# A change to a kernel

A Trainium2 kernel in raw Bass. Each change is traced through the code before it is run; then its result is given, and at the end why.

## The inputs

From the reference program:

~~~python
kernel_name = 'mk_decoder_postln_d1_seqx_r8_d5aff5'
~~~

The reference program's inputs, by name, type and shape:

~~~text
x: float32 [64, 64, 256]
ctx_2048: float32 [64, 64, 256]
mask_1xSxS2_ff0: float32 [1, 64, 64]
L0_attn_qkv: float32 [256, 768]
L0_attn_o_proj: float32 [256, 256]
L0_attn_gamma: float32 [256]
L0_attn_beta: float32 [256]
L0_xattn_Wq: float32 [256, 2048]
L0_xattn_bq: float32 [2048]
L0_xattn_Wk: float32 [256, 512]
L0_xattn_bk: float32 [512]
L0_xattn_Wv: float32 [256, 512]
L0_xattn_bv: float32 [512]
L0_xattn_Wo: float32 [2048, 256]
L0_xattn_qn_w: float32 [128]
L0_xattn_kn_w: float32 [128]
L0_ffn_gate_w: float32 [64, 256]
L0_ffn_gu_w: float32 [64, 128, 256]
L0_ffn_dp_w: float32 [64, 256, 64]
L0_ffn_sh_gate_w: float32 [64, 256]
L0_ffn_sh_up_w: float32 [64, 256]
L0_ffn_sh_down_w: float32 [256, 64]
L0_ffn_sh_gate1_w: float32 [1, 256]
~~~

## The kernel

This version passes the check below. Parts that the changes do not touch are left out, as marked.

~~~python
from collections import namedtuple
from contextlib import ExitStack
import concourse.bass as bass
from concourse import mybir
F32 = mybir.dt.float32
F32R = mybir.dt.float32r
BF16 = mybir.dt.bfloat16
I32 = mybir.dt.int32
U32 = mybir.dt.uint32
ALU = mybir.AluOpType
ACT = mybir.ActivationFunctionType
AX = mybir.AxisListType
P = 128
B, S, D = 64, 64, 256
C = D // P
N = B * S
TILES = N // P
HEADS, KV, HD = 16, 4, 128
PAIRS = HEADS // 2
QW, KW = HEADS * HD, KV * HD
EXPERTS, INNER, TOP_K = 64, 64, 8
# ... lines 22 to 24 left out
XW = 272
# ... lines 26 to 47 left out
HI, LO = 0, 1
PASSES = ((HI, HI), (LO, HI), (HI, LO))
def decoder(nc, x, ctx, mask, qkv, o_proj, gamma, beta, wq, bq, wk, bk, wv, bv, wo, qn_w, kn_w, router, gate_up,
# ... lines 51 to 61 left out
    count = kept.enter_context(nc.sbuf_tensor("count", [P, EXPERTS], F32))
    jump = kept.enter_context(nc.sbuf_tensor("jump", [P, EXPERTS], F32))
    w8 = kept.enter_context(nc.sbuf_tensor("w8", [P, TILES, TOP_K], F32))
    weights = {name: kept.enter_context(nc.semaphore(name)) for name in ("gu_in", "dp_in", "tables_in")}
    scattered = [kept.enter_context(nc.semaphore(f"scattered{n}")) for n in range(2)]
    xrow = [kept.enter_context(nc.sbuf_tensor(f"xrow{n}", [P, XW], F32)) for n in range(2)]
# ... lines 68 to 74 left out
    attention_phase(nc, attention, x, ctx, mask, qkv, o_proj, gamma, beta, wq, bq, wk, bk, wv, bv, wo, qn_w, kn_w,
                    router, x1_d, slot_d, row_d, meta_d, place_d, first_d, bound_d, count, jump, gate_up, down, gu, dp,
                    places, rows, slot_of, weights, scattered, xrow)
# ... lines 78 to 81 left out
    expert_phase(nc, expert, combine, out, slot_d, row_d, meta_d, y_d, shared_d, place_d, first_d, bound_d, count, jump, w8, gu, dp,
                 places, rows, slot_of, weights, scattered, down)
    kept.close()
Tile = namedtuple("Tile", "n slot uses")
def wait_alone(eng, signal, count, held):
    eng.wait_ge(signal, count)
# ... lines 88 to 97 left out
ctx_loaded ctx_hi ctx_lo k_projected v2_projected k_biased v2_copied v2_biased k_squared k_sumsq k_var k_rstd
k_normed k_transposed kt_copied q_projected q_biased q_squared q_sumsq q_var q_rstd q_normed_a q_normed_b q_transposed
qt_copied scored cross_masked cross_max cross_shifted cross_exp cross_sum cross_recip cross_probs cross_pt
cross_pt_copied cross_out ot_hi ot_lo cross_proj h2_done h2_stats h2_moments h2_var h2_rstd x2_normed x2_transposed
x2t_copied routed logits_copied top8 top_removed top_mask top_bias route_exp shared_exp route_kept route_sum
# ... lines 103 to 106 left out
token_named ranked placed counted slots_kept slots_sorted meta_stored row_stored0 row_stored1
""".split()
def attention_phase(nc, sig, x, ctx, mask, qkv, o_proj, gamma, beta, wq, bq, wk, bk, wv, bv, wo, qn_w, kn_w, router,
                    x1_d, slot_d, row_d, meta_d, place_d, first_d, bound_d, count, jump, gate_up, down, gu, dp,
                    places, rows, slot_of, weights, scattered, xrow):
    with ExitStack() as stack:
        def sb(name, shape, dt=F32):
            return stack.enter_context(nc.sbuf_tensor(name, shape, dt))
        wq_w = [sb(f"wq_w{n}", [P, C, QW], F32R) for n in (HI, LO)]
        wkv_w = [sb(f"wkv_w{n}", [P, C, 2 * KW], F32R) for n in (HI, LO)]
# ... lines 117 to 120 left out
        q_work = sb("q_work", [P, 2 * QW])
        bq_b = sb("bq_b", [P, QW])
        bkv_b = sb("bkv_b", [P, 2 * KW])
# ... lines 124 to 132 left out
        x1t = [sb(f"x1t{n}", [P, C, P], F32R) for n in (HI, LO)]
        ctx_in = sb("ctx_in", [P, C, P])
        ctxt = [sb(f"ctxt{n}", [P, C, P], F32R) for n in (HI, LO)]
        k2 = sb("k2", [P, KV, HD])
        v2_new = sb("v2_new", [P, KW])
        k2s = sb("k2s", [P, KV, HD])
        with nc.sbuf_tensor("wo_stage", [P, HEADS * D], F32) as wo_stage:
# ... lines 140 to 142 left out
        router_w = sb("router_w", [P, C, EXPERTS + 1])
# ... lines 144 to 171 left out
        q2 = q_work[:, 0:QW].rearrange("p (h d) -> p h d", d=HD)
        q2s = q_work[:, QW:2 * QW].rearrange("p (h d) -> p h d", d=HD)
# ... lines 174 to 176 left out
        kv_stage = stage_b[:, 0:C * 2 * KW]
        qkv_stage = stage_b[:, C * 2 * KW:C * (2 * KW + 3 * D)]
# ... lines 179 to 190 left out
        x2t = sb("x2t", [P, C, P])
        logits = sb("logits", [P, EXPERTS + 1])
        top = sb("top", [P, TOP_K])
        rest = sb("rest", [P, EXPERTS])
        chosen = sb("chosen", [P, EXPERTS], BF16)
        ranks = sb("ranks", [P, EXPERTS])
        before = sb("before", [P, P], BF16)
        ones = sb("ones", [P, P], BF16)
        starts = sb("starts", [P, EXPERTS])
        ends = sb("ends", [P, EXPERTS])
        beyond = sb("beyond", [P, EXPERTS])
        extra = sb("extra", [P, EXPERTS])
        pages = sb("pages", [P, EXPERTS])
        pages_i = [sb(f"pages_i{n}", [P, EXPERTS], I32) for n in range(2)]
        scan = [sb(f"page_scan{n}", [P, 2 * EXPERTS]) for n in range(2)]
        top_neg = sb("top_neg", [P, 1])
        rexp = sb("rexp", [P, EXPERTS])
        rkept = sb("rkept", [P, EXPERTS])
        rsum = sb("rsum", [P, 1])
        rrec = sb("rrec", [P, 1])
        meta = sb("meta", [P, 2 * EXPERTS])
        which = sb("which", [P, 3])
        bounds = sb("bounds", [P, 3, 3])
        whole_small = sb("whole_small", [P, 2, 3, 2], I32)
        sh_e = sb("sh_e", [P, 1])
        sh_p = sb("sh_p", [P, 1])
        def bank(name, n):
# ... lines 218 to 223 stand in the diff
            if tile is not None:
                stage(tile.n, *which)
        def at_slot(tile, stage, *which):
            if tile is not None:
                stage(tile, *which)
        def flat(a):
            return a.rearrange("p a b -> p (a b)")
        half = HEADS // 2
        SMALL = 9
        LAG = 5
        FIRST = LAG + 1
        TABLES = 8
        def pipeline(eng, step, until=TILES, ahead=None, middle=None):
            def peeled(i):
                step(*(Tile(i - k, (i - k) % 2, (i - k) // 2) if 0 <= i - k < TILES else None
                       for k in range(LAG + 1)))
            for i in range(FIRST):
                if ahead:
# ... lines 242 to 253 left out
            for i in range(until, TILES + LAG):
# ... lines 255 to 257 left out
        def _(sp):
# ... lines 259 to 274 left out
            def store_row(tile):
                t, slot, uses = tile
# ... lines 277 to 280 left out
                sp.dma_start(row_d[bass.ts(t, P), :], xrow[slot][:, :])\
                    .then_inc(sig[f"row_stored{slot}"], 16)
# ... lines 283 to 286 left out
            def load_down():
                sp.wait_ge(sig["qk_projected"], TILES)
                sp.wait_ge(sig["v_projected"], TILES)
                sp.wait_ge(sig["q_projected"], 4 * TILES)
                sp.wait_ge(sig["k_projected"], TILES)
                sp.wait_ge(sig["v2_projected"], TILES)
# ... lines 293 to 304 left out
            def load_most_gate_up():
                sp.wait_ge(sig["q_transposed"], 2 * TILES)
                sp.wait_ge(sig["k_transposed"], TILES)
                sp.wait_ge(sig["v2_biased"], TILES)
                load_gate_up(0, 8)
            def load_last_gate_up():
                sp.wait_ge(sig["cross_proj"], TILES)
                load_gate_up(8, GROUPS)
            def more(t):
                return t is not None and not (isinstance(t, int) and t + 1 >= TILES)
# ... lines 315 to 317 left out
            def clear(t):
                if isinstance(t, int) and t < FAR_FROM:
# ... lines 320 to 322 left out
                elif pages_left:
# ... lines 324 to 329 left out
            def step(a, b, c, d, e, f):
# ... lines 331 to 338 left out
                if c is not None and isinstance(c.n, int) and c.n == TILES - 1:
                    load_down()
                if d is not None and isinstance(d.n, int) and d.n == TILES - 1:
                    load_most_gate_up()
                if e is not None and isinstance(e.n, int) and e.n == TILES - 1:
# ... lines 344 to 351 left out
            sp.dma_start(kv_parts[:, :, 0:KW], split3(wk)).then_inc(sig["wkv_loaded"], 16)
            sp.dma_start(kv_parts[:, :, KW:2 * KW], split3(wv)).then_inc(sig["wkv_loaded"], 16)
            sp.dma_start(ctx_in[:, :, :], ctx[:, :, 0:P]).then_inc(sig["ctx_loaded"], 16)
            def ahead(i):
                if i == 1:
                    sp.dma_start(q_work[:, :].rearrange("p (c n) -> p c n", c=C), split3(wq))\
# ... lines 358 to 361 left out
            pipeline(sp, step, TILES - 2, ahead, middle=all_pages_sent)
# ... lines 363 to 374 left out
            sp.wait_ge(sig["meta_stored"], 16 * TILES)
            for slot in range(2):
                sp.wait_ge(sig[f"row_stored{slot}"], 16 * (TILES // 2))
        @block.gpsimd
        def _(pool):
            nc.gpsimd.memset(minus_half[:, :], -0.5).then_inc(sig["constants"], 1)
            for slot in range(2):
                nc.gpsimd.memset(xrow[slot][:, :], 0.0).then_inc(sig["rows_cleared"], 1)
            nc.gpsimd.memset(zeros[:, :], 0.0).then_inc(sig["rows_cleared"], 1)
            nc.gpsimd.memset(ones[:, :], 1.0).then_inc(sig["tables_made"], 1)
            nc.gpsimd.memset(p1t[:, :], 1.0).then_inc(sig["order_made"], 1)
            nc.gpsimd.iota(count[:, :], [[REGION, EXPERTS]], base=1, channel_multiplier=0,
# ... lines 387 to 394 left out
            for slot in range(2):
                nc.gpsimd.iota(xrow[slot][:, TOK:TOK + 1], [[0, 1]], base=COLS * P * (slot - 2), channel_multiplier=COLS,
# ... lines 397 to 403 left out
            nc.gpsimd.tensor_copy(before[:, :], p1t[:, :]).then_inc(sig["tables_made"], 1)
# ... lines 405 to 418 left out
            def ahead(i):
                if i == 1:
                    pool.wait_ge(sig["wkv_hi"], 1)
                    nc.gpsimd.tensor_tensor(flat(wkv_w[LO][:, :, :]), kv_stage,
                                            flat(wkv_w[HI][:, :, :]).bitcast(F32), ALU.subtract)\
# ... lines 424 to 433 left out
            def scale_x(t):
# ... lines 435 to 437 left out
                nc.gpsimd.tensor_tensor(x_n[:, :], x_g[:, :], beta_b[:, :], ALU.add).then_inc(sig["x_normed"], 1)
# ... lines 439 to 443 left out
            def square_keys(t):
                pool.wait_ge(sig["k_biased"], t + 1)
                nc.gpsimd.tensor_tensor(k2s[:, :, :], k2[:, :, :], k2[:, :, :], ALU.mult).then_inc(sig["k_squared"], 1)
# ... lines 447 to 451 left out
            def scale_keys(t):
                pool.wait_ge(sig["k_rstd"], t + 1)
                nc.gpsimd.tensor_tensor(k2s[:, :, :], k2[:, :, :], k2_rs[:, :].unsqueeze(2).to_broadcast([P, KV, HD]),
                                        ALU.mult).then_inc(sig["k_normed"], 1)
            def bias_values(t):
                if isinstance(t, int) and t == 0:
                    pool.wait_ge(sig["small_loaded"], 16 * SMALL)
                pool.wait_ge(sig["v2_copied"], t + 1)
                pool.wait_ge(sig["cross_out"], 2 * t)
                nc.gpsimd.tensor_tensor(flat(v2[:, :, :]), v2_new[:, :], bkv_b[:, KW:2 * KW], ALU.add)\
                    .then_inc(sig["v2_biased"], 1)
            def scatter(tile, k):
                t, slot, uses = tile
                if k == 0:
                    if isinstance(t, int) and t == 0:
# ... lines 467 to 469 left out
                nc.gpsimd.indirect_dma_start(
                    out=slot_d[:, :],
                    out_offset=bass.IndirectOffsetOnAxis(ap=xrow[slot][:, SLOT8 + k:SLOT8 + k + 1].bitcast(U32), axis=0),
                    in_=xrow[slot][:, :], in_offset=None, bounds_check=SLOT_ROWS - 1, oob_is_err=False)\
                    .then_inc(scattered[slot], 16)
# ... lines 475 to 494 left out
        def _(pe):
            def transpose_in(target, source):
                for c in range(C):
                    last = nc.tensor.transpose(target[:, c * P:(c + 1) * P], source[:, c * P:(c + 1) * P],
                                               identity[:, :])
                return last
            def product(target, left, right):
                for n, (a, b) in enumerate(PASSES):
                    for c in range(C):
                        last = nc.tensor.matmul(target, left[a][:, c, :], right(b, c), start=(n == 0 and c == 0),
                                                stop=(n == len(PASSES) - 1 and c == C - 1))
                return last
# ... lines 507 to 510 left out
            def self_project(t):
                if isinstance(t, int) and t == 0:
                    pe.wait_ge(sig["qkv_lo"], 1)
                pe.wait_ge(sig["xn_lo"], t + 1)
                product(bank_a[:, 1, :], xnt, lambda b, c: qkv_w[b][:, c, 0:2 * D]).then_inc(sig["qk_projected"], 1)
                product(bank_a[:, 0, 0:D], xnt, lambda b, c: qkv_w[b][:, c, 2 * D:3 * D])\
                    .then_inc(sig["v_projected"], 1)
            def self_transpose(t):
                pe.wait_ge(sig["qk_copied"], t + 1)
                pe.wait_ge(sig["v_copied"], t + 1)
                for c in range(2 * C):
                    last = nc.tensor.transpose(bank_a[:, 0, c * P:(c + 1) * P], qk[:, c * P:(c + 1) * P],
                                               identity[:, :])
                last.then_inc(sig["qk_transposed"], 1)
            def self_score(t):
                pe.wait_ge(sig["qkt_copied"], t + 1)
                for c in range(C):
                    last = nc.tensor.matmul(bank_a[:, 1, 0:P], qkt[:, c, :], qkt[:, C + c, :], start=(c == 0),
                                            stop=(c == C - 1))
                last.then_inc(sig["self_scored"], 1)
            def self_probs_transpose(t):
                pe.wait_ge(sig["self_probs"], t + 1)
                pe.wait_ge(sig["x1_lo"], t)
                nc.tensor.transpose(bank_b[:, 0, 0:P], p1n[:, :], identity[:, :]).then_inc(sig["self_pt"], 1)
            def self_attend(t):
                pe.wait_ge(sig["self_pt_copied"], t + 1)
                for c in range(C):
                    last = nc.tensor.matmul(bank_b[:, 0, c * P:(c + 1) * P], v[:, c * P:(c + 1) * P], p1t[:, :],
                                            start=True, stop=True)
                last.then_inc(sig["self_out"], 1)
            def self_output(t):
                if isinstance(t, int) and t == 0:
                    pe.wait_ge(sig["small_loaded"], 16 * SMALL)
                pe.wait_ge(sig["self_ot"], t + 1)
                for c in range(C):
                    last = nc.tensor.matmul(bank_b[:, 0, 0:D], o1t[:, c, :], o_w[:, c, :], start=(c == 0),
                                            stop=(c == C - 1))
                last.then_inc(sig["self_proj"], 1)
            def x1_transpose(t):
                pe.wait_ge(sig["x1_normed"], t + 1)
                transpose_in(bank_b[:, 0, :], x1).then_inc(sig["x1_transposed"], 1)
            def query_project(t, g):
                if isinstance(t, int) and t == 0 and g == 0:
                    pe.wait_ge(sig["wq_lo"], 1)
                if g == 0:
# ... lines 556 to 588 stand in the diff
                last.then_inc(sig["k_transposed"], 1)
            def cross_score(t):
                pe.wait_ge(sig["kt_copied"], t + 1)
                pe.wait_ge(sig["qt_copied"], 2 * t + 2)
                for n in range(2):
                    for p in range(PAIRS):
                        last = nc.tensor.matmul(bank_c[:, n, p * S:(p + 1) * S],
                                                q2t[:, n, 2 * p:2 * p + 2, :].rearrange("p h s -> p (h s)"),
                                                k2t[:, p // 2, n * S:(n + 1) * S], start=True, stop=True)
                    last.then_inc(sig["scored"], 1)
            def cross_probs_transpose(t):
                pe.wait_ge(sig["cross_probs"], t + 1)
                pe.wait_ge(sig["h2_done"], t)
                for p in range(PAIRS):
                    last = nc.tensor.transpose(bank_d[:, p // 4, (p % 4) * P:(p % 4 + 1) * P],
                                               s2[:, p, :, :].rearrange("p a b -> p (a b)"), identity[:, :])
                last.then_inc(sig["cross_pt"], 1)
            def cross_attend(t, m):
                if m:
                    pe.wait_ge(sig["ot_lo"], 4 * t + 2)
                else:
                    pe.wait_ge(sig["cross_pt_copied"], t + 1)
                    pe.wait_ge(sig["v2_biased"], t + 1)
                for g in range(2 * m, 2 * m + 2):
                    for n in range(2):
                        last = nc.tensor.matmul(bank_d[:, n, (g % 2) * 256:(g % 2 + 1) * 256],
                                                v2[n * S:(n + 1) * S, g, :], p2t[n * S:(n + 1) * S, 2 * g:2 * g + 2, :],
                                                start=True, stop=True)
                last.then_inc(sig["cross_out"], 1)
            def cross_output(t):
                if isinstance(t, int) and t == 0:
                    pe.wait_ge(sig["wo_lo"], 1)
                pe.wait_ge(sig["ot_lo"], 4 * t + 4)
                for n, (a, b) in enumerate(PASSES):
                    for h in range(HEADS):
                        last = nc.tensor.matmul(bank_d[:, 0, 0:D], o2t[a][:, h, :], wo_w[b][:, h, :],
                                                start=(n == 0 and h == 0),
                                                stop=(n == len(PASSES) - 1 and h == HEADS - 1))
                last.then_inc(sig["cross_proj"], 1)
            def x2_transpose(tile):
# ... lines 629 to 639 stand in the diff
                if isinstance(t, int) and t == 0:
# ... lines 641 to 648 stand in the diff
                at(d, query_transpose, 0)
                at_slot(f, x2_transpose)
                at(b, self_project)
                at(f, route_score)
                at(c, self_output)
                at(b, self_transpose)
                at(d, key_transpose)
                at(d, query_transpose, 1)
                at(b, self_score)
                at(f, rank)
                at(e, cross_attend, 1)
                at(d, cross_score)
                at(c, x1_transpose)
                at(a, x_transpose)
                at(e, cross_output)
                at(c, query_project, 0)
                at(c, query_project, 1)
                at(c, query_project, 2)
                at(c, query_project, 3)
# ... lines 668 to 670 left out
                at(c, value_project)
# ... lines 672 to 675 left out
        def _(act):
            def copy(done, target, source, start, count):
                act.wait_ge(sig[start], count)
                nc.scalar.activation(target, source, ACT.Copy).then_inc(sig[done], 1)
            def self_exp(t):
# ... lines 681 to 683 left out
                if isinstance(t, int) and t == 0:
                    copy("wq_hi", flat(wq_w[HI][:, :, :]), q_work[:, :], "wq_loaded", 16)
            def square_queries(t, g):
                act.wait_ge(sig["q_biased"], 4 * t + g + 1)
                nc.scalar.activation(q2s[:, 4 * g:4 * g + 4, :], q2[:, 4 * g:4 * g + 4, :], ACT.Square)\
                    .then_inc(sig["q_squared"], 1)
            def x_high(t):
                copy("xn_hi", flat(xnt[HI][:, :, :]), bank_a[:, 0, 0:D], "xn_transposed", t + 1)
                if isinstance(t, int) and t == 0:
                    copy("wkv_hi", flat(wkv_w[HI][:, :, :]), kv_stage, "wkv_loaded", 32)
            def copy_qk(t):
                copy("qk_copied", qk[:, :], bank_a[:, 1, :], "qk_projected", t + 1)
            def copy_v(t):
                copy("v_copied", v[:, :], bank_a[:, 0, 0:D], "v_projected", t + 1)
            def copy_qkt(t):
                copy("qkt_copied", flat(qkt[:, :, :]), bank_a[:, 0, :], "qk_transposed", t + 1)
            def copy_self_probs(t):
                copy("self_pt_copied", p1t[:, :], bank_b[:, 0, 0:P], "self_pt", t + 1)
            def copy_self_out(t):
                copy("self_ot", flat(o1t[:, :, :]), bank_b[:, 0, 0:D], "self_out", t + 1)
            def x1_high(t):
                copy("x1_hi", flat(x1t[HI][:, :, :]), bank_b[:, 0, 0:D], "x1_transposed", t + 1)
            def ctx_high(t):
                act.wait_ge(sig["v2_projected"], t)
# ... lines 708 to 721 stand in the diff
                act.wait_ge(sig["k_transposed"], t + 1)
                nc.scalar.activation(flat(k2t[:, :, :]), bank_e[:, 0, :], ACT.Copy, scale=key_scale[:, :])\
                    .then_inc(sig["kt_copied"], 1)
            def copy_queries(t, n):
                copy("qt_copied", q2t[:, :, n * half:(n + 1) * half, :].rearrange("p b h s -> p h b s"),
                     flat(bank_c[:, :, :]).rearrange("p (h b s) -> p h b s", b=2, s=S), "q_transposed", 2 * t + n + 1)
            def cross_exp(t):
                act.wait_ge(sig["cross_shifted"], t + 1)
                rows = s2[:, :, :, :].rearrange("p a b c -> p (a b c)")
                nc.scalar.activation(rows, rows, ACT.Exp).then_inc(sig["cross_exp"], 1)
            def cross_out_high(t, m):
                if isinstance(t, int) and t == 0 and m == 0:
                    act.wait_ge(sig["wo_lo"], 1)
                for n in range(2):
                    copy("ot_hi", o2t[HI][:, m * half:(m + 1) * half, n * S:(n + 1) * S],
                         bank_d[:, n, :].rearrange("p (h s) -> p h s", s=S), "cross_out", 2 * t + m + 1)
            def route_exp(t):
                act.wait_ge(sig["top_bias"], t + 1)
                nc.scalar.activation(rexp[:, :], logits[:, 0:EXPERTS], ACT.Exp, bias=top_neg[:, :])\
                    .then_inc(sig["route_exp"], 1)
                nc.scalar.activation(sh_e[:, :], logits[:, EXPERTS:EXPERTS + 1], ACT.Exp, scale=-1.0)\
# ... lines 743 to 767 left out
            copy("qkv_hi", flat(qkv_w[HI][:, :, :]), qkv_stage, "qkv_loaded", 16)
            for part, source in ((bq_b[:, :], bq), (bkv_b[:, 0:KW], bk), (bkv_b[:, KW:2 * KW], bv)):
# ... lines 770 to 775 left out
            act.dma_start(router_w[:, :, :], split3(router)).then_inc(sig["small_loaded"], 16)
            pipeline(act, step)
        @block.vector
        def _(dve):
            def low(done, target, source, high, ready, count):
                dve.wait_ge(sig[ready], count)
# ... lines 782 to 795 left out
            def x_norm(t):
                normalise("x_hat", x_hat[:, :], x_in, x_mv, x_rs, "x", t + 1)
                if isinstance(t, int) and t == 0:
                    low("qkv_lo", flat(qkv_w[LO][:, :, :]), qkv_stage, flat(qkv_w[HI][:, :, :]), "qkv_hi", 1)
            def x_low(t):
                low("xn_lo", flat(xnt[LO][:, :, :]), bank_a[:, 0, 0:D], flat(xnt[HI][:, :, :]), "xn_hi", t + 1)
            def self_mask(t):
                dve.wait_ge(sig["self_scored"], t + 1)
                nc.vector.tensor_tensor(s1[:, :], bank_a[:, 1, 0:P], causal[:, :], ALU.add)\
# ... lines 805 to 809 left out
            def self_normalise(t):
                dve.wait_ge(sig["self_exp"], t + 1)
                nc.vector.reciprocal(p1_rec[:, :], p1_sum[:, :]).then_inc(sig["self_recip"], 1)
                dve.wait_ge(sig["self_recip"], t + 1)
                nc.vector.tensor_scalar_mul(p1n[:, :], p1[:, :], p1_rec[:, :]).then_inc(sig["self_probs"], 1)
                if isinstance(t, int) and t == 0:
                    low("wq_lo", flat(wq_w[LO][:, :, :]), q_work[:, :], flat(wq_w[HI][:, :, :]), "wq_hi", 1)
            def x1_add(t):
                dve.wait_ge(sig["self_proj"], t + 1)
                dve.wait_ge(sig["x_res_loaded"], 16 * t + 16)
                nc.vector.scalar_tensor_tensor(h1[:, :], x_res[:, :], 2.0, bank_b[:, 0, 0:D], ALU.mult, ALU.add)\
                    .then_inc(sig["h1_done"], 1)
                dve.wait_ge(sig["h1_done"], t + 1)
                moments(h1, h1_stat, h1_mv, h1_ve, "h1", t + 1)
            def x1_norm(t):
                dve.wait_ge(sig["x1_stored"], 16 * t)
                normalise("x1_normed", x1[:, :], h1, h1_mv, h1_rs, "h1", t + 1)
            def x1_low(t):
                low("x1_lo", flat(x1t[LO][:, :, :]), bank_b[:, 0, 0:D], flat(x1t[HI][:, :, :]), "x1_hi", t + 1)
            def ctx_low(t):
# ... lines 830 to 836 stand in the diff
                dve.wait_ge(sig[name + "_sumsq"], n1)
                nc.vector.tensor_scalar(ve, ss, 1.0 / HD, RMS_EPS, ALU.mult, ALU.add)\
                    .then_inc(sig[name + "_var"], 1)
            def key_square(t):
                dve.wait_ge(sig["k_squared"], t + 1)
                mean_square(k2s[:, :, :], k2_ss[:, :], k2_ve[:, :], "k", t + 1)
                if isinstance(t, int) and t == 0:
# ... lines 844 to 850 stand in the diff
                dve.wait_ge(sig["q_squared"], 4 * t + 2 * n + 2)
                mean_square(q2s[:, heads, :], q2_ss[:, heads], q2_ve[:, heads], "q", 2 * t + n + 1)
            def query_norm(t):
                dve.wait_ge(sig["q_rstd"], 2 * t + 1)
                nc.vector.tensor_tensor(q2s[:, 0:half, :], q2[:, 0:half, :],
                                        q2_rs[:, 0:half].unsqueeze(2).to_broadcast([P, half, HD]), ALU.mult)\
                    .then_inc(sig["q_normed_a"], 1)
            def cross_mask(t, n):
                dve.wait_ge(sig["scored"], 2 * t + n + 1)
                nc.vector.tensor_tensor(s2[:, :, n, :], bank_c[:, n, :].rearrange("p (a e) -> p a e", e=S),
                                        mask_t[:, :].unsqueeze(1).to_broadcast([P, PAIRS, S]), ALU.add)\
                    .then_inc(sig["cross_masked"], 1)
            rows = s2[:, :, :, :].rearrange("p a b c -> p (a b) c")
            def cross_max(t):
                dve.wait_ge(sig["cross_masked"], 2 * t + 2)
                nc.vector.reduce_max(s2_max[:, :], rows, AX.X).then_inc(sig["cross_max"], 1)
            def cross_shift(t):
                dve.wait_ge(sig["cross_max"], t + 1)
                nc.vector.tensor_tensor(rows, rows, s2_max[:, :].unsqueeze(2).to_broadcast([P, HEADS, S]),
                                        ALU.subtract).then_inc(sig["cross_shifted"], 1)
            def cross_sum(t):
                dve.wait_ge(sig["cross_exp"], t + 1)
                nc.vector.tensor_reduce(s2_sum[:, :], rows, AX.X, ALU.add).then_inc(sig["cross_sum"], 1)
# ... lines 874 to 881 left out
                    low("ot_lo", o2t[LO][:, m * half:(m + 1) * half, n * S:(n + 1) * S],
                        bank_d[:, n, :].rearrange("p (h s) -> p h s", s=S),
                        o2t[HI][:, m * half:(m + 1) * half, n * S:(n + 1) * S], "ot_hi", 4 * t + 2 * m + n + 1)
            def x2_add(t):
                dve.wait_ge(sig["cross_proj"], t + 1)
                dve.wait_ge(sig["x1_res_loaded"], 16 * t + 16)
                nc.vector.tensor_tensor(h2[:, :], x1_res[:, :], bank_d[:, 0, 0:D], ALU.add).then_inc(sig["h2_done"], 1)
                dve.wait_ge(sig["h2_done"], t + 1)
                moments(h2, h2_stat, h2_mv, h2_ve, "h2", t + 1)
            def x2_norm(tile):
                t, slot, uses = tile
                if isinstance(t, int) and t < 2:
                    dve.wait_ge(sig["rows_numbered"], 2)
                else:
                    dve.wait_ge(scattered[slot], 16 * TOP_K * uses)
                    dve.wait_ge(sig[f"row_stored{slot}"], 16 * uses)
                normalise("x2_normed", xrow[slot][:, 0:D], h2, h2_mv, h2_rs, "h2", t + 1)
                token = xrow[slot][:, TOK:TOK + 1]
                nc.vector.tensor_scalar_add(token, token, float(2 * COLS * P)).then_inc(sig["token_named"], 1)
# ... lines 901 to 907 stand in the diff
                nc.vector.tensor_scalar_mul(top_neg[:, :], top[:, 0:1], -1.0).then_inc(sig["top_bias"], 1)
                nc.vector.match_replace(rest[:, :], top[:, :], logits[:, 0:EXPERTS], REMOVED)\
                    .then_inc(sig["top_removed"], 1)
                dve.wait_ge(sig["top_removed"], n1)
                nc.vector.tensor_tensor(chosen[:, :], rest[:, :], logits[:, 0:EXPERTS], ALU.not_equal)\
                    .then_inc(sig["top_mask"], 1)
            def route_weigh(tile):
                t, slot, uses = tile
                n1 = t + 1
                dve.wait_ge(sig["top_mask"], n1)
                dve.wait_ge(sig["route_exp"], n1)
                nc.vector.tensor_tensor(rkept[:, :], rexp[:, :], chosen[:, :], ALU.mult).then_inc(sig["route_kept"], 1)
                dve.wait_ge(sig["shared_exp"], n1)
                nc.vector.tensor_scalar_add(sh_p[:, :], sh_e[:, :], 1.0).then_inc(sig["shared_plus"], 1)
                dve.wait_ge(sig["route_kept"], n1)
                nc.vector.tensor_reduce(rsum[:, :], rkept[:, :], AX.X, ALU.add).then_inc(sig["route_sum"], 1)
                dve.wait_ge(sig["shared_plus"], n1)
                nc.vector.reciprocal(xrow[slot][:, GATE:GATE + 1], sh_p[:, :]).then_inc(sig["shared_gate"], 1)
# ... lines 926 to 931 left out
            def mid_way():
                half_way.append(True)
                dve.wait_ge(sig["counted"], MIDDLE)
                nc.vector.tensor_tensor(pages[:, :], count[:, :], starts[:, :], ALU.subtract)\
                    .then_inc(sig["mid_step"], 1)
                dve.wait_ge(sig["mid_step"], 1)
                nc.vector.tensor_scalar(pages_i[0][:, :], pages[:, :], float(P - 1 - NEAR), 0.0, ALU.add, ALU.max)\
# ... lines 939 to 945 left out
                for k in range(6):
                    dve.wait_ge(sig["mid_step"], 5 + k)
                    old, new, d = scan[k % 2], scan[1 - k % 2], 1 << k
                    nc.vector.tensor_tensor(new[:, EXPERTS:], old[:, EXPERTS:], old[:, EXPERTS - d:2 * EXPERTS - d],
                                            ALU.add).then_inc(sig["mid_step"], 1)
                dve.wait_ge(sig["mid_step"], 11)
                nc.vector.tensor_tensor(pages[:, :], scan[0][:, EXPERTS:], pages[:, :], ALU.subtract)\
                    .then_inc(sig["mid_step"], 1)
                dve.wait_ge(sig["mid_step"], 12)
                nc.vector.tensor_scalar(extra[:, :], pages[:, :], float(P), float(FAR_ROW), ALU.mult, ALU.add)\
                    .then_inc(sig["mid_step"], 1)
                dve.wait_ge(sig["mid_step"], 13)
                nc.vector.tensor_tensor(jump[:, :], extra[:, :], ends[:, :], ALU.subtract).then_inc(sig["mid_step"], 1)
                dve.wait_ge(sig["mid_step"], 14)
            def place(tile):
                t, slot, uses = tile
                n1 = t + 1
                if isinstance(t, int) and t == 0:
                    dve.wait_ge(sig["tables_made"], TABLES)
# ... lines 965 to 973 stand in the diff
                    n2 = t + (1 - MIDDLE)
                    nc.vector.tensor_tensor(beyond[:, :], ranks[:, :], ends[:, :], ALU.is_ge)                        .then_inc(sig["beyond_found"], 1)
                    dve.wait_ge(sig["beyond_found"], n2)
                    nc.vector.tensor_tensor(extra[:, :], beyond[:, :], jump[:, :], ALU.mult)                        .then_inc(sig["beyond_moved"], 1)
                    dve.wait_ge(sig["beyond_moved"], n2)
                    nc.vector.tensor_tensor(ranks[:, :], ranks[:, :], extra[:, :], ALU.add).then_inc(sig["moved"], 1)
                    dve.wait_ge(sig["moved"], n2)
                nc.vector.tensor_tensor(meta[:, 0:EXPERTS], ranks[:, :], chosen[:, :], ALU.mult)\
                    .then_inc(sig["slots_kept"], 1)
                wait_alone(dve, sig["slots_kept"], n1, sig["dve_held"])
                nc.vector.max(xrow[slot][:, SLOT8:SLOT8 + TOP_K].bitcast(U32), meta[:, 0:EXPERTS])\
                    .then_inc(sig["slots_sorted"], 1)
            scratch = stage_b[:, 0:16 * EXPERTS].rearrange("p (n e) -> p n e", e=EXPERTS)
            counts, tiles, opened = (scratch[:, n, :] for n in range(3))
            junk = scratch[:, 3:11, :]
            small = stage_b[:, 16 * EXPERTS:16 * EXPERTS + 96].rearrange("p (n c) -> p n c", c=3)
            expert, pair, group, by_pair, by_group, earlier, n_to, n_before, depth, jump_to, jump_before, jumped, moved, held, \
                far, over, back, skipped, row, start, short, first, base_row, scaled = (small[:, n, :] for n in range(24))
            rowi, place_of = (whole_small[:, n, :, :] for n in range(2))
            cum = scan[0][:, EXPERTS:]
            def table_counts():
                dve.wait_ge(sig["counted"], TILES)
                nc.vector.tensor_tensor(counts, count[:, :], starts[:, :], ALU.subtract)\
# ... lines 997 to 1007 left out
            def table_scan(k):
# ... lines 1009 to 1011 left out
                nc.vector.tensor_tensor(new[:, EXPERTS:], old[:, EXPERTS:], old[:, EXPERTS - d:2 * EXPERTS - d],
                                        ALU.add).then_inc(sig["counted_up"], 1)
# ... lines 1014 to 1016 left out
            def table_find(c):
# ... lines 1018 to 1021 left out
                nc.vector.tensor_scalar(junk[:, 0, :], cum, i, None, ALU.is_le, ALU.add, accum_out=expert[:, c:c + 1])\
                    .then_inc(sig["found"], 1)
                nc.vector.tensor_scalar(junk[:, 1, 0:EXPERTS // 2], scan[0][:, EXPERTS + 1::2], i, None, ALU.is_le,
                                        ALU.add, accum_out=pair[:, c:c + 1]).then_inc(sig["found"], 1)
                nc.vector.tensor_scalar(junk[:, 7, 0:EXPERTS // 6], scan[0][:, EXPERTS + 5::6], i, None, ALU.is_le,
                                        ALU.add, accum_out=group[:, c:c + 1]).then_inc(sig["found"], 1)
# ... lines 1028 to 1031 left out
            def table_depth():
# ... lines 1033 to 1037 left out
                nc.vector.tensor_scalar(start, expert, float(REGION), 1.0, ALU.mult, ALU.add)\
# ... lines 1039 to 1048 left out
                nc.vector.tensor_tensor(by_group, by_group, by_pair, ALU.add)\
                    .then_inc(sig["row_found"], 1)
                dve.wait_ge(sig["row_found"], 3)
                nc.vector.scalar_tensor_tensor(rowi[:, :, 1], expert, float(INNER * GROUP), by_group,
                                               ALU.mult, ALU.add).then_inc(sig["depth"], 1)
            def table_rows():
# ... lines 1055 to 1057 left out
                nc.vector.scalar_tensor_tensor(over, depth, -float(P), held, ALU.mult, ALU.add)\
                    .then_inc(sig["depth"], 1)
                nc.vector.scalar_tensor_tensor(place_of[:, :, 0], pair, 512.0 - 2 * INNER, scaled,
                                               ALU.mult, ALU.add).then_inc(sig["depth"], 1)
                dve.wait_ge(sig["depth"], 10)
                nc.vector.tensor_scalar(short, over, -float(P), 0.0, ALU.add, ALU.min)\
# ... lines 1064 to 1066 left out
            def table_starts():
# ... lines 1068 to 1070 left out
                nc.vector.scalar_tensor_tensor(bounds[:, 1, :], skipped, -float(P), held, ALU.mult, ALU.add)\
                    .then_inc(sig["depth"], 1)
                nc.vector.tensor_tensor(base_row, start, moved, ALU.add).then_inc(sig["depth"], 1)
                dve.wait_ge(sig["depth"], 16)
                nc.vector.scalar_tensor_tensor(row, depth, float(P), back, ALU.mult, ALU.add)\
# ... lines 1076 to 1081 left out
                nc.vector.tensor_tensor(rowi[:, :, 0], first, base_row, ALU.add).then_inc(sig["depth"], 1)
                nc.vector.tensor_tensor(bounds[:, 0, :], first, base_row, ALU.add).then_inc(sig["depth"], 1)
# ... lines 1084 to 1115 left out
            def ahead(i):
                if i == 0:
                    dve.wait_ge(sig["causal_made"], 1)
                elif i == 2:
# ... lines 1120 to 1149 left out
def expert_phase(nc, sig, end, out, slot_d, row_d, meta_d, y_d, shared_d, place_d, first_d, bound_d, count, jump, w8, gu, dp,
                 places, rows, slot_of, weights, scattered, down):
    with ExitStack() as stack:
        def sb(name, shape, dt=F32):
            return stack.enter_context(nc.sbuf_tensor(name, shape, dt))
# ... lines 1155 to 1182 left out
        slots = sb("slots", [P, TILES, TOP_K], U32)
        slots_f = slots[:, :, :].bitcast(F32)
        metas = sb("metas", [P, TILES // 2, 2 * EXPERTS])
        shared_kept = sb("shared_kept", [P, 2 * KEPT, D])
        w_match = sb("w_match", [P, TOP_K, EXPERTS])
        def bank(name, n):
            return stack.enter_context(nc.psum_tensor(name, [P, n, 512], F32))
# ... lines 1190 to 1198 left out
        META_STEPS, META_TILES = (4, 16, 60, 88), TILES // 4
# ... lines 1200 to 1221 left out
        def _(sp):
# ... lines 1223 to 1255 left out
            def load(s):
# ... lines 1257 to 1259 left out
                if number(s) == 0:
                    sp.wait_ge(weights["tables_in"], 48)
                    for slot in range(2):
                        sp.wait_ge(scattered[slot], 16 * TOP_K * (TILES // 2))
# ... lines 1264 to 1295 left out
            for t in range(TILES):
                load_results(t)
        @block.gpsimd
        def _(pool):
# ... lines 1300 to 1329 left out
            for t in range(TILES):
                root(t)
        @block.tensor
        def _(pe):
# ... lines 1334 to 1409 left out
            for t in range(TILES):
                gather(t)
        @block.scalar
        def _(act):
# ... lines 1414 to 1449 left out
            act.wait_ge(sig["w_summed"], TILES)
            for t in range(TILES + 3):
                if t < TILES:
# ... lines 1453 to 1455 left out
            for n in range(4):
                act.wait_ge(end[f"out_stored{n}"], 16 * (TILES // 4))
        @block.vector
        def _(dve):
            def table_slots():
                dve.wait_ge(sig["numbered"], 2)
                dve.wait_ge(weights["tables_in"], 48)
                nc.vector.tensor_scalar(slot_of[:, 0, :], slot_of[:, 0, :], part[:, :], None, ALU.add)\
# ... lines 1464 to 1486 left out
            def name_row(s):
                n = number(s)
                dve.wait_ge(sig["row_matched"], 2 * n + 2)
                nc.vector.tensor_tensor(named[n % 2][:, :], matched[n % 2][:, :], x_in[s % 8][:, :, TOK], ALU.add)\
# ... lines 1491 to 1508 left out
            def copy_y(s):
# ... lines 1510 to 1517 left out
                for j in range(2):
                    last = nc.vector.scalar_tensor_tensor(home[:, j, :], bank_y[:, j, 0:D],
                                                          x_in[s % 8][:, j, GATE:GATE + 1], x_in[s % 8][:, j, 0:D],
                                                          ALU.mult, ALU.add)
                last.then_inc(sig["y_copied"], 1)
            def find_weights(n):
# ... lines 1524 to 1536 left out
                elif stage == 1:
# ... lines 1538 to 1541 left out
                else:
                    dve.wait_ge(sig["w_kept"], t + 1)
                    nc.vector.tensor_reduce(w8[:, t, :], w_match[:, :, :], AX.X, ALU.add).then_inc(sig["w_summed"], 1)
            for s in range(STEPS + 3):
# ... lines 1546 to 1559 left out
                if now and 0 <= n < 3 * TILES:
                    find_weights(n)
            def chain(t, k):
# ... lines 1563 to 1568 left out
                nc.vector.scalar_tensor_tensor(total[t % 4][:, :], results[t % LOADS][:, k, :], w8[:, t, k:k + 1],
                                               total[t % 4][:, :] if k else bank_s[:, t % 4, 0:D], ALU.mult, ALU.add)\
# ... lines 1571 to 1586 left out
            dve.wait_ge(sig["w_summed"], TILES)
            for t in range(TILES + 2):
                for k in range(BY_DVE):
                    if t < TILES:
                        chain(t, k)
                    if 0 <= t - 1 < TILES:
                        if k == 0:
                            stats(t - 1)
                        elif k == 1:
                            moments(t - 1)
                        elif k == 2:
                            spread(t - 1)
                    if k == 2 and 0 <= t - 2 < TILES:
# ... lines 1600 to 1635 left out
~~~

## The check

Each version is built for the chip and then run in the instruction-level simulator with its race detector on. The run must end, and the outputs must be finite and agree with the reference within bounds. A version can fail by a data race, a semaphore race, a deadlock, NaN or inf, wrong values, a read of memory that it has not written, or a refusal by the build. The simulator fills memory that was never written with NaN and refuses most reads of bytes that still belong to an earlier tile.

## Change 1, to the kernel above

~~~diff
--- before.py
+++ after.py
@@ -218,6 +218,8 @@
             return stack.enter_context(nc.psum_tensor(name, [P, n, 512], F32))
         bank_a, bank_b, bank_c, bank_d, bank_e = bank("bank_a", 2), bank("bank_b", 1), bank("bank_c", 2), \
             bank("bank_d", 2), bank("bank_e", 1)
+        bank_r = bank_e[:, 0, 0:D]
+        turns = [bank_c[:, 0, :], bank_c[:, 1, :], bank_e[:, 0, :]]
         def split3(w):
             return w.rearrange("(c p) n -> p c n", p=P)
         def at(tile, stage, *which):
@@ -556,33 +558,39 @@
                     pe.wait_ge(sig["x1_lo"], t + 1)
                 if g < 2:
                     pe.wait_ge(sig["cross_masked"], 2 * t)
+                elif g == 2:
+                    pe.wait_ge(sig["kt_copied"], t)
+                    if not (isinstance(t, int) and t < 3):
+                        pe.wait_ge(sig["counted"], t - 2)
                 else:
-                    pe.wait_ge(sig["q_biased"], 4 * t + g - 1)
-                product(bank_c[:, g % 2, :], x1t, lambda b, c: wq_w[b][:, c, g * 512:(g + 1) * 512])\
+                    pe.wait_ge(sig["q_biased"], 4 * t + 1)
+                product(turns[g % 3], x1t, lambda b, c: wq_w[b][:, c, g * 512:(g + 1) * 512])\
                     .then_inc(sig["q_projected"], 1)
             def key_project(t):
                 if isinstance(t, int) and t == 0:
                     pe.wait_ge(sig["wkv_lo"], 1)
                 pe.wait_ge(sig["ctx_lo"], t + 1)
+                pe.wait_ge(sig["q_biased"], 4 * t + 2)
+                product(turns[1], ctxt, lambda b, c: wkv_w[b][:, c, 0:KW]).then_inc(sig["k_projected"], 1)
+            def value_project(t):
                 pe.wait_ge(sig["q_biased"], 4 * t + 3)
-                product(bank_c[:, 0, :], ctxt, lambda b, c: wkv_w[b][:, c, 0:KW]).then_inc(sig["k_projected"], 1)
-            def value_project(t):
-                pe.wait_ge(sig["q_biased"], 4 * t + 4)
-                product(bank_c[:, 1, :], ctxt, lambda b, c: wkv_w[b][:, c, KW:2 * KW]).then_inc(sig["v2_projected"], 1)
+                product(turns[2], ctxt, lambda b, c: wkv_w[b][:, c, KW:2 * KW]).then_inc(sig["v2_projected"], 1)
             def query_transpose(t, n):
                 pe.wait_ge(sig["q_normed_b" if n else "q_normed_a"], t + 1)
                 if n:
                     pe.wait_ge(sig["qt_copied"], 2 * t + 1)
                 else:
+                    pe.wait_ge(sig["q_biased"], 4 * t + 4)
                     pe.wait_ge(sig["k_biased"], t + 1)
-                    pe.wait_ge(sig["v2_copied"], t + 1)
                 for h in range(half):
                     last = nc.tensor.transpose(bank_c[:, h // 4, (h % 4) * P:(h % 4 + 1) * P], q2s[:, n * half + h, :],
                                                identity[:, :])
                 last.then_inc(sig["q_transposed"], 1)
             def key_transpose(t):
                 pe.wait_ge(sig["k_normed"], t + 1)
-                if not (isinstance(t, int) and t < 2):
+                if isinstance(t, int) and t < 2:
+                    pe.wait_ge(sig["v2_copied"], t + 1)
+                else:
                     pe.wait_ge(sig["logits_copied"], t - 1)
                 for g in range(KV):
                     last = nc.tensor.transpose(bank_e[:, 0, g * P:(g + 1) * P], k2s[:, g, :], identity[:, :])
@@ -629,11 +637,12 @@
                 t, slot, uses = tile
                 pe.wait_ge(sig["x2_normed"], t + 1)
                 pe.wait_ge(sig["counted"], t)
-                transpose_in(bank_e[:, 0, :], xrow[slot]).then_inc(sig["x2_transposed"], 1)
+                pe.wait_ge(sig["v2_copied"], min(t + 3, TILES) if isinstance(t, int) else t + 3)
+                transpose_in(bank_r, xrow[slot]).then_inc(sig["x2_transposed"], 1)
             def route_score(t):
                 pe.wait_ge(sig["x2t_copied"], t + 1)
                 for c in range(C):
-                    last = nc.tensor.matmul(bank_e[:, 0, 0:EXPERTS + 1], x2t[:, c, :], router_w[:, c, :],
+                    last = nc.tensor.matmul(bank_r[:, 0:EXPERTS + 1], x2t[:, c, :], router_w[:, c, :],
                                             start=(c == 0), stop=(c == C - 1))
                 last.then_inc(sig["routed"], 1)
             def rank(t):
@@ -641,8 +650,8 @@
                     pe.wait_ge(sig["tables_made"], TABLES)
                 pe.wait_ge(sig["top_mask"], t + 1)
                 pe.wait_ge(sig["kt_copied"], min(t + 3, TILES) if isinstance(t, int) else t + 3)
-                nc.tensor.matmul(bank_e[:, 0, 0:EXPERTS], before[:, :], chosen[:, :], start=True, stop=True)
-                nc.tensor.matmul(bank_e[:, 0, EXPERTS:2 * EXPERTS], ones[:, :], chosen[:, :], start=True, stop=True)\
+                nc.tensor.matmul(bank_r[:, 0:EXPERTS], before[:, :], chosen[:, :], start=True, stop=True)
+                nc.tensor.matmul(bank_r[:, EXPERTS:2 * EXPERTS], ones[:, :], chosen[:, :], start=True, stop=True)\
                     .then_inc(sig["ranked"], 1)
             def step(a, b, c, d, e, f):
                 at(c, self_attend)
@@ -708,14 +717,14 @@
                 copy("ctx_hi", flat(ctxt[HI][:, :, :]), flat(ctx_in[:, :, :]), "ctx_loaded", 16 * t + 16)
             def copy_values(t):
                 act.wait_ge(sig["v2_biased"], t)
-                copy("v2_copied", v2_new[:, :], bank_c[:, 1, :], "v2_projected", t + 1)
+                copy("v2_copied", v2_new[:, :], turns[2], "v2_projected", t + 1)
                 if isinstance(t, int) and t == 0:
                     copy("wo_hi", flat(wo_w[HI][:, :, :]), wo_stage[:, :], "wo_loaded", 16)
             def copy_cross_probs(t):
                 copy("cross_pt_copied", flat(p2t[:, :, :]), flat(bank_d[:, :, :]), "cross_pt", t + 1)
             def copy_x2(t):
                 act.wait_ge(sig["routed"], t)
-                copy("x2t_copied", flat(x2t[:, :, :]), bank_e[:, 0, 0:D], "x2_transposed", t + 1)
+                copy("x2t_copied", flat(x2t[:, :, :]), bank_r, "x2_transposed", t + 1)
             def copy_keys(t):
                 if isinstance(t, int) and t == 0:
                     act.wait_ge(sig["key_scale"], 1)
@@ -830,7 +839,7 @@
                 low("ctx_lo", flat(ctxt[LO][:, :, :]), flat(ctx_in[:, :, :]), flat(ctxt[HI][:, :, :]), "ctx_hi", t + 1)
             def bias_keys(t):
                 dve.wait_ge(sig["k_projected"], t + 1)
-                nc.vector.tensor_tensor(flat(k2[:, :, :]), bank_c[:, 0, :], bkv_b[:, 0:KW], ALU.add)\
+                nc.vector.tensor_tensor(flat(k2[:, :, :]), turns[1], bkv_b[:, 0:KW], ALU.add)\
                     .then_inc(sig["k_biased"], 1)
             def mean_square(squares, ss, ve, name, n1):
                 nc.vector.tensor_reduce(ss, squares, AX.X, ALU.add).then_inc(sig[name + "_sumsq"], 1)
@@ -844,7 +853,7 @@
                     low("wo_lo", flat(wo_w[LO][:, :, :]), wo_stage[:, :], flat(wo_w[HI][:, :, :]), "wo_hi", 1)
             def query_bias(t, g):
                 dve.wait_ge(sig["q_projected"], 4 * t + g + 1)
-                nc.vector.tensor_tensor(q_work[:, g * 512:(g + 1) * 512], bank_c[:, g % 2, :],
+                nc.vector.tensor_tensor(q_work[:, g * 512:(g + 1) * 512], turns[g % 3],
                                         bq_b[:, g * 512:(g + 1) * 512], ALU.add).then_inc(sig["q_biased"], 1)
             def query_square(t, n):
                 heads = slice(n * half, (n + 1) * half)
@@ -901,7 +910,7 @@
             def route_choose(t):
                 n1 = t + 1
                 dve.wait_ge(sig["routed"], n1)
-                nc.vector.tensor_copy(logits[:, :], bank_e[:, 0, 0:EXPERTS + 1]).then_inc(sig["logits_copied"], 1)
+                nc.vector.tensor_copy(logits[:, :], bank_r[:, 0:EXPERTS + 1]).then_inc(sig["logits_copied"], 1)
                 wait_alone(dve, sig["logits_copied"], n1, sig["dve_held"])
                 nc.vector.max(top[:, :], logits[:, 0:EXPERTS]).then_inc(sig["top8"], 1)
                 dve.wait_ge(sig["top8"], n1)
@@ -965,9 +974,9 @@
                 else:
                     dve.wait_ge(sig["counted"], t)
                 dve.wait_ge(sig["ranked"], n1)
-                nc.vector.tensor_tensor(ranks[:, :], bank_e[:, 0, 0:EXPERTS], count[:, :], ALU.add)\
+                nc.vector.tensor_tensor(ranks[:, :], bank_r[:, 0:EXPERTS], count[:, :], ALU.add)\
                     .then_inc(sig["placed"], 1)
-                nc.vector.tensor_tensor(count[:, :], bank_e[:, 0, EXPERTS:2 * EXPERTS], count[:, :], ALU.add)\
+                nc.vector.tensor_tensor(count[:, :], bank_r[:, EXPERTS:2 * EXPERTS], count[:, :], ALU.add)\
                     .then_inc(sig["counted"], 1)
                 dve.wait_ge(sig["placed"], n1)
                 if half_way:
~~~

### Trace

1. Hunks in order.
- Names: `bank_r` is `bank_e[:, 0, 0:D]`. `turns` is bank_c[0], bank_c[1], bank_e[0], each 512 fp32 wide.
- `query_project`: the target becomes `turns[g % 3]`. g==2 waits `kt_copied` t and `counted` t-2, and g==3 waits `q_biased` 4t+1.
- `key_project`: bank_c[0] becomes bank_c[1], with `q_biased` 4t+2. `value_project`: bank_c[1] becomes bank_e, with `q_biased` 4t+3.
- `query_transpose` 0: drops `v2_copied`, adds `q_biased` 4t+4. `key_transpose`: t<2 waits `v2_copied` t+1.
- `x2_transpose`: adds `v2_copied` min(t+3, TILES). `route_score`, `rank`, `copy_x2`, `route_choose`, `place`: renamed to `bank_r`, same columns.
- `copy_values`, `bias_keys`, `query_bias`: read from `turns`.

2. Shapes. TILES is 4096/128 = 32. `bank_r` is [128, 256]; the columns used are 0:256, 0:65, 0:64 and 64:128, all inside it. Each `turns` entry is one 2 KiB bank, and a product of N=512 fills exactly one. VectorE `query_bias` and `bias_keys` take one PSUM input plus SBUF `bq_b`/`bkv_b`, which is legal; ScalarE `copy_values` reads PSUM, also legal. No space is added. `transpose_in` already sliced an access pattern, so slicing `bank_r` is the same kind of operation.

3. Step alignment. `peeled` gives a=i, b=i-1, c=i-2, d=i-3, e=i-4, f=i-5. With f=t, d is t+2 and c is t+3. The printed TensorE order is: self_attend(c), query_transpose(d,0), x2_transpose(f), self_project(b), route_score(f), …, key_transpose(d), query_transpose(d,1), self_score(b), rank(f), cross_attend(e,1), cross_score(d), …, query_project(c,0..3), three unseen lines, value_project(c). Between steps the last bank_e writer is therefore `value_project` of the previous step's c.

4. bank_e, start of a step: can x2_transpose(t) overwrite values not yet copied? The previous step's c was tile t+2, and its copy takes `v2_copied` to t+3. The wait is exactly t+3. First: t=0 at i=5 waits 3, for tiles 0, 1 and 2. Middle: t=10 waits 13. Last: t=29, 30, 31 wait 32 through `min`. In the loop t is a register and i stays below 32, so t is at most 26 and t+3 at most 29.

5. bank_e, `key_transpose`. Tiles 0 and 1 run at i=3 and 4, with no f. `value_project(0)` was at i=2, and `pe.wait_ge(sig["v2_copied"], t + 1)` covers it. For tile 2 (i=5) the step's x2_transpose(0) already waited `v2_copied` 3, and `logits_copied` 1 is route_choose(0). For tile u, `logits_copied` u-1 is f's tile u-2. For tile 31 (i=34, f=29) it is 30. No reader is left behind.

6. bank_e, `rank` then query 2. `rank(t)` still waits `kt_copied` t+3, which is the key copy of d=t+2. Then query_project(u=t+3, 2) needs the rank readers gone: `pe.wait_ge(sig["counted"], t - 2)` is u-2 = t+1, place(t)'s second add. Both PSUM reads in `place` sit on VectorE's strict FIFO queue, with the `counted` read the later of the two. Could the `ranks` read still be running when `counted` fires? The Trainium skill describes a pipe flush in which a next VectorE op that is held does not start until the pipe empties, but warns that this is no data-visibility fence. Here the earlier access only reads PSUM, and its stream has been consumed by then. A held-back read is not suggested by that text. u=0, 1, 2 (i=2, 3, 4) have no f, and the skip at t<3 matches. u=3 waits `counted` 1 and u=31 waits 29, with f=28 at i=33. `kt_copied` u covers the key copy of tile u-1 even when no f exists, as for u=1 at i=3.

7. bank_e, query 2 then values. VectorE query_bias(u,2) reads `turns[2]` and brings `q_biased` to 4u+3. `value_project` waits 4u+3, so the order closes. The product opens with `start`, so the `has_written` bits left by rank or transpose are cleared for that bank.

8. bank_c[0]. Sequence: query 0, query 3, then next-step query_transpose. Query 0 waits `cross_masked` 2u, both masks of tile u-1, whose cross_score precedes it in the same step. Query 3 waits `q_biased` 4u+1, bias 0 done. query_transpose(u,0) waits 4u+4, bias 3 done.

9. bank_c[1]. Query 1 also waits `cross_masked` 2u. `key_project` waits 4u+2, bias 1 done. query_transpose(u,0) waits `k_biased` u+1. The removed `v2_copied` wait guarded values that no longer live here; its replacement on bank_e is in steps 4 and 5.

10. SBUF effects of looser waits. Query 2 no longer waits for bias 0. Can query_bias(u,2) overwrite `q_work` of tile u-1 still in use? `q_projected` for g=2 comes behind g=0 on TensorE, where matmuls complete in program order. g=0 waited `cross_masked` 2u, which follows cross_score(u-1), `qt_copied` and the transposes reading `q2s`. `ctxt` is guarded by `v2_projected` in `ctx_high`, unchanged. `v2_new` keeps `act.wait_ge(sig["v2_biased"], t)`.

11. Counter meaning. `q_projected` is still bumped in g order, `q_biased` likewise, and `query_bias` waits 4t+g+1. Each semaphore keeps its incrementing instructions, so no new pair of increments can meet one wait.

12. Deadlock: new wait edges. x2_transpose's `v2_copied` t+3 is the value query_transpose(d=t+2, 0) waited for earlier in the same step in the old code, so it adds no new cycle there. In the drain all 32 copies have a TensorE producer behind them. `kt_copied` u was already needed for rank and cross_score. key_transpose's t<2 wait was likewise satisfied earlier by the old query_transpose.

13. Deadlock: `counted` u-2 is new inside the step. It needs VectorE to reach place(f) before it blocks on query_bias(c,2). place waits `ranked`, issued earlier on TensorE, and `counted` t, itself from the previous place. Queries 0 and 1 come before the wait, so biases 0 and 1 ahead of place do no harm. Bias 2 ahead of place on VectorE would close a cycle. The VectorE step list is left out (lines 1084 to 1115), so the order is not visible. `rank` sits ahead of all projections on TensorE, which favours an early place. No printed line shows a cycle.

14. Weighing. Every bank_e and bank_c handover has a wait with matching counts at the first, middle and last tiles. The riskiest new access is the query-2 product into bank_e right after `rank`, closed by `pe.wait_ge(sig["counted"], t - 2)` together with `kt_copied` t. The residual risk is a hang if VectorE places tile f after bias 2 of tile c, which the unseen list decides. The forecast is a pass.

Verdict before the run: it passes the check (chance of passing: 77 in 100).

### Result

The version passed the check. It also gave the right result on a Trainium2 chip.

## Why change 1 passed

A near version failed with a data race:

~~~text
PsumBankConflict: PSUM bank conflict (core 0): PE WRITE(bank_b) and the earlier Activation READ(bank_b) both use PSUM bank 2, partitions 0-31, and nothing orders them: the earlier instruction is Activation instruction #81 and engine PE is only synchronized with Activation instructions through #79.
Prior Instruction I-3194 : ACT Activation wait:S[self_out]>=4 out=[dt.float32@o1t_set:[[256, 128], [1, 256]]] in=[dt.float32@bank_b_set:[[512, 128], [1, 256]], 0, 1, 0] func=ActivationFunctionType.Copy  update:S[self_ot]++1
[cut]
~~~

From that version to this one:

~~~diff
--- before.py
+++ after.py
@@ -219,5 +219,5 @@
         bank_a, bank_b, bank_c, bank_d, bank_e = bank("bank_a", 2), bank("bank_b", 1), bank("bank_c", 2), \
             bank("bank_d", 2), bank("bank_e", 1)
-        bank_r = bank_b[:, 0, D:2 * D]
+        bank_r = bank_e[:, 0, 0:D]
         turns = [bank_c[:, 0, :], bank_c[:, 1, :], bank_e[:, 0, :]]
         def split3(w):
@@ -561,4 +561,6 @@
                 elif g == 2:
                     pe.wait_ge(sig["kt_copied"], t)
+                    if not (isinstance(t, int) and t < 3):
+                        pe.wait_ge(sig["counted"], t - 2)
                 else:
                     pe.wait_ge(sig["q_biased"], 4 * t + 1)
@@ -587,5 +589,8 @@
             def key_transpose(t):
                 pe.wait_ge(sig["k_normed"], t + 1)
-                pe.wait_ge(sig["v2_copied"], t + 1)
+                if isinstance(t, int) and t < 2:
+                    pe.wait_ge(sig["v2_copied"], t + 1)
+                else:
+                    pe.wait_ge(sig["logits_copied"], t - 1)
                 for g in range(KV):
                     last = nc.tensor.transpose(bank_e[:, 0, g * P:(g + 1) * P], k2s[:, g, :], identity[:, :])
@@ -633,4 +638,5 @@
                 pe.wait_ge(sig["x2_normed"], t + 1)
                 pe.wait_ge(sig["counted"], t)
+                pe.wait_ge(sig["v2_copied"], min(t + 3, TILES) if isinstance(t, int) else t + 3)
                 transpose_in(bank_r, xrow[slot]).then_inc(sig["x2_transposed"], 1)
             def route_score(t):
@@ -644,4 +650,5 @@
                     pe.wait_ge(sig["tables_made"], TABLES)
                 pe.wait_ge(sig["top_mask"], t + 1)
+                pe.wait_ge(sig["kt_copied"], min(t + 3, TILES) if isinstance(t, int) else t + 3)
                 nc.tensor.matmul(bank_r[:, 0:EXPERTS], before[:, :], chosen[:, :], start=True, stop=True)
                 nc.tensor.matmul(bank_r[:, EXPERTS:2 * EXPERTS], ones[:, :], chosen[:, :], start=True, stop=True)\
~~~

The rule comes from the message and agrees with the Trainium skill's PSUM page: two engines must not touch one bank in the same partitions unordered, even at disjoint columns.

In the near version `bank_r = bank_b[:, 0, D:2 * D]` put the router in the bank of self-attention. The prior access, `wait:S[self_out]>=4`, is `copy_self_out` for tile 3, reading `bank_b[:, 0, 0:D]`. At i=5, TensorE issues `self_attend` for c=3, then `x2_transpose` and `route_score` for f=0. `route_score` waited only for `x2t_copied` 1, which does not follow this copy. `route_score` is the likely writer; the message does not name its stage.

This version sets `bank_r = bank_e[:, 0, 0:D]`, as the kernel before the change did with literal `bank_e` slices. bank_e then has four users (router, keys, query 2 and values), and the handovers hold: `v2_copied` at t+3 before `x2_transpose`, `logits_copied` or `v2_copied` before `key_transpose`, `kt_copied` before `rank`, and `pe.wait_ge(sig["counted"], t - 2)` with `kt_copied` before query 2, and `q_biased` 4t+3 before `value_project`. At i=5, u=3 waits `counted` 1, so `place` for tile 0 has read its ranks. Dropping that line alone was not run.

The trace in hindsight. The forecast was right. Steps 4 to 7 decided it, taking bank_e as one bank and checking each handover between router, keys, query 2 and values. One phrase is too wide: step 13 puts `rank` ahead of all projections on TensorE, but `self_project` for b comes before it; `rank` does precede the four query projections, which is all that step needs. The recount agrees: `x2_transpose` for t=0 waits 3 and for t=29 waits 32; `key_transpose` for tile 31 waits `logits_copied` 30; query 2 for u=31 waits `counted` 29 at i=33. Step 13 rested on the left-out VectorE step list; the simulator and chip runs settle that doubt, since neither hung. Step 6's order of the two `place` reads rested on VectorE's queue; the simulator's detector accepted it.

To carry over. When PSUM work moves between banks, list every engine's access to the whole destination bank, disjoint columns included, in issue order, and check that each TensorE write is ordered behind the last reader, for instance by a wait on its semaphore at the right tile count.
